# A change to a kernel

A Trainium2 kernel in raw Bass. Each change is traced through the code before it is run; then its result is given, and at the end why.

## The inputs

From the reference program:

~~~python
kernel_name = 'mk_gnn_ffn_d1_gnn_r32_9ae4b2'
~~~

The reference program's inputs, by name, type and shape:

~~~text
x: float32 [3125, 256]
src: int32 [50000]
dst: int32 [50000]
L0_gnn_Wq: float32 [256, 256]
L0_gnn_Wk: float32 [256, 256]
L0_gnn_Wv: float32 [256, 256]
L0_gnn_O_w: float32 [256, 256]
L0_gnn_O_b: float32 [256]
L0_gnn_ln1_w: float32 [256]
L0_gnn_ln1_b: float32 [256]
L0_gnn_f1_w: float32 [256, 512]
L0_gnn_f1_b: float32 [512]
L0_gnn_f2_w: float32 [512, 256]
L0_gnn_f2_b: float32 [256]
L0_gnn_ln2_w: float32 [256]
L0_gnn_ln2_b: float32 [256]
L0_gnn_gru_w_ih: float32 [256, 768]
L0_gnn_gru_w_hh: float32 [256, 768]
L0_gnn_gru_b_ih: float32 [768]
L0_gnn_gru_b_hh: float32 [768]
L0_ffn_Wg: float32 [256, 8]
L0_ffn_bg: float32 [8]
L0_ffn_bias: float32 [8]
L0_ffn_W1: float32 [8, 256, 512]
L0_ffn_b1: float32 [8, 512]
L0_ffn_W2: float32 [8, 512, 256]
L0_ffn_b2: float32 [8, 256]
~~~

## The kernel

This version passes the check below. Parts that the changes do not touch are left out, as marked.

~~~python
import concourse.bass as bass
from concourse import mybir
from contextlib import ExitStack
def gnn_moe_layer(nc, x, src, dst, Wq, Wk, Wv, O_w, O_b, ln1_w, ln1_b, f1_w, f1_b, f2_w, f2_b,
                  ln2_w, ln2_b, w_ih, w_hh, b_ih, b_hh, Wg, bg, gbias, W1, b1, W2, b2, out):
    f32, f16, i32, u32 = mybir.dt.float32, mybir.dt.float16, mybir.dt.int32, mybir.dt.uint32
    ALU, ACT, AX = mybir.AluOpType, mybir.ActivationFunctionType, mybir.AxisListType.X
    ds = bass.ds
    N, D = x.shape
    C = D // 128
    H, DH = 8, 32
    HG = 128 // DH
    G = H // HG
    QB = 448
    NB = -(-N // QB)
    NP = NB * QB
    T = 4
    NT = QB // T
    E = src.shape[0]
    EK = 4
    EG = -(-E // (EK * 128))
    ELAST = E - (EG - 1) * EK * 128
    RING = 8
    NTT = NB * T
    FAR = 1000000
    SPLIT = 512
    F = f1_w.shape[1]
    FT = F // 128
    NE, FE = W1.shape[0], W1.shape[2]
    ET = FE // 128
    SCALE = float(DH) ** -0.5
    EPS = 1e-5
    LAST = N - (NB - 1) * QB
    LROWS = LAST - (T - 1) * NT
    x1_rows = nc.dram_tensor("x1_rows", (NP, D), f32, kind="Internal").ap()
    x1_split = nc.dram_tensor("x1_split", (NP, 2 * D), f16, kind="Internal").ap()
    ctx = ExitStack()
    with ctx:
        def sb(name, shape, dt=f32):
            return ctx.enter_context(nc.sbuf_tensor(name, shape, dt))
        def sem(name):
            return ctx.enter_context(nc.semaphore(name))
        WB = sb("WB", [128, NE * C * FE + NE * ET * D])
# ... lines 44 to 49 left out
        qkv = WB[0:NT, o:o + 2 * 3 * D].rearrange("p (r w) -> p r w", r=2)
        o += 2 * 3 * D
        prod = WB[0:NT, o:o + H * H * DH]
        o += H * H * DH
        scores = WB[0:NT, o:o + H * H]
# ... lines 55 to 57 left out
        WU = C * FE
# ... lines 59 to 61 left out
        RB = sb("RB", [128, RING * EK * 2 * D], f16)
        x1s = RB[0:NT, 0:NTT * 2 * D].rearrange("p (i w d) -> p i w d", i=NTT, w=2)
        WQKV = sb("WQKV", [128, C * 3 * D])
        wqkv = WQKV[:, :].rearrange("p (c w) -> p c w", c=C)
        vecs = WQKV[0:NT, :].rearrange("p (v d) -> p v d", v=6)
# ... lines 67 to 73 left out
        bhh = sb("bhh", [128, 3 * C])
        brz = sb("brz", [128, 2 * C])
        b1s = sb("b1s", [128, NE, ET])
        b2s = sb("b2s", [NE, D])
        Wgs = sb("Wgs", [128, C, NE])
        gb = sb("gb", [NT, 2, NE])
        hT = sb("hT", [128, C, QB])
        yT = [sb(f"yT{l}", [128, 2 * C * QB], f16) for l in range(2)]
        HD = sb("HD", [128, 2 * ET * QB])
        hid16 = HD[:, :].bitcast(f16).rearrange("p (r l f n) -> p r l f n", r=2, l=2, f=ET)
        relu32 = sb("relu32", [128, ET, QB])
        x1 = [HD[0:NT, r * T * D:(r + 1) * T * D].rearrange("p (t d) -> p t d", t=T) for r in range(2)]
        h = sb("h", [NT, T, D])
        acc = sb("acc", [NT, 2 * T * D])
        xd = sb("xd", [NT, T, D])
        x1b = sb("x1b", [NT, T, D])
        gates = sb("gates", [128, 4 * C * QB])
        rT, zT, nT, uT = (gates[:, i * C * QB:(i + 1) * C * QB].rearrange("p (c n) -> p c n", c=C) for i in range(4))
        fh = gates[:, 0:FT * QB].rearrange("p (f n) -> p f n", f=FT)
        attT = nT
        STAGES = 3
        stage = [gates[:, r * WU:(r + 1) * WU] for r in range(STAGES)]
        edge_i = gates[0:EG, 0:2 * EK * 128].bitcast(i32).rearrange("p (w e) -> p w e", w=2)
        edge_f = gates[0:EG, 2 * EK * 128:4 * EK * 128].rearrange("p (w e) -> p w e", w=2)
        ident = sb("ident", [128, 128])
        mean_var = sb("mean_var", [NT, NTT, 2])
        rstd = sb("rstd", [NT, NTT])
        stats = sb("stats", [NT, T, 6])
        halfneg = sb("halfneg", [NT, T])
# ... lines 103 to 119 left out
        before = sb("before", [NTT, NTT])
# ... lines 121 to 133 left out
        combT = sb("combT", [NE, QB])
        iota8 = sb("iota8", [NT, NE])
        dmv = sb("dmv", [NT, T, 2])
        dsd = sb("dsd", [NT, T])
        drs = sb("drs", [NT, T])
        pair = [ctx.enter_context(nc.psum_tensor(f"pair{i}", [128, 2, 512], f32)) for i in range(4)]
        bank = [pair[i // 2][:, i % 2, :] for i in range(8)]
        def by_nodes(p):
            return pair[p][0:NT, :, :].rearrange("p a (u d) -> p (a u) d", u=2)
        S = {}
        for name in ("w_in x_in0 x_in1 x_in2 x_in3 x_in4 x_in5 x_in6 consts pad_set edges_in edges_f edges_tr tables "
                     "hit_done hit_tr rng_done rng_tr ranges "
                     "st_done mv_done pool_ve rstd_done ln_done tr_done tr_act proj qkv_done sc_done ex_done x1_done x1_hi x1_lo x1_stored0 x1_stored1 x1_out chain "
                     "idx_in rows_ready gath0 gath1 gath2 gath3 gath4 gath5 gath6 gath7 onehot_set row_used agg att "
                     "dw_in d_small dw_prep stage_in0 stage_in1 stage_in2 w_hi w_lo "
                     "d_x x1b_in d_hT d_hTe d_ho d_mv d_sd d_h d_f1 d_fT d_f2 d_g1 d_g2 d_tr d_u d_w d_n d_gT d_gn d_x2 d_y d_lg "
                     "d_dd d_ex d_comb d_cT d_cTe d_b2 d_acc0 d_yl d_h1 d_he d_lo d_ye d_acc d_out0 d_out1").split():
            S[name] = sem(name)
        WS = 256.0
        CREDIT = RING * EK
        block = ctx.enter_context(nc.Block())
        def col(t, c, w=1):
            return t[:, c:c + w] if isinstance(c, int) else t[:, ds(c, w)]
        def half(t, b, size):
            return t[:, (b % 2) * size:(b % 2 + 1) * size] if isinstance(b, int) else t[:, ds((b % 2) * size, size)]
        def acc_of(b):
            return half(acc, b, T * D).rearrange("p (t d) -> p t d", t=T)
        def yT_of(l, b):
            return half(yT[l], b, C * QB).rearrange("p (c n) -> p c n", c=C)
        def groups_of(eng, i):
            first = eng.value_load(col(ranges, i), min_val=0, max_val=EG - 1)
            count = eng.value_load(col(ranges, NTT + i), min_val=1, max_val=EG)
            done = eng.value_load(col(ranges, 2 * NTT + i), min_val=0, max_val=(NTT - 1) * EG)
            return first, count, done
        def group(first, n):
            return nc.s_assert_within(first + n, 0, EG - 1, skip_runtime_bounds_check_because="a tile's groups end with the last group")
        @block.sync
        def _(sp):
# ... lines 172 to 195 left out
            for b in range(NB):
                sp.wait_ge(S["x1_done"], T * (b + 1))
                sp.dma_start(x1_rows[b * QB:(b + 1) * QB, :].rearrange("(t p) d -> p t d", p=NT), x1[b % 2]).then_inc(S[f"x1_stored{b % 2}"], 16)
                sp.wait_ge(S["x1_lo"], T * (b + 1))
                sp.dma_start(x1_split[b * QB:(b + 1) * QB, :].rearrange("(t p) d -> p t d", p=NT), x1s[:, b * T:(b + 1) * T, :, :].rearrange("p t w d -> p t (w d)")).then_inc(S["x1_out"], 16)
            for v, a in enumerate((O_b, ln1_w, ln1_b, f2_b, ln2_w, ln2_b)):
                sp.dma_start(vecs[:, v, :], a.partition_broadcast(NT)).then_inc(S["dw_in"], 16)
            sp.wait_ge(S["x1_stored0"], 16 * (NB - NB // 2))
            sp.wait_ge(S["x1_out"], 16 * NB)
            sp.dma_start(xd[:, :, :], x[0:QB, :].rearrange("(t p) d -> p t d", p=NT)).then_inc(S["d_x"], 16)
            sp.dma_start(x1b[:, :, :], x1_rows[0:QB, :].rearrange("(t p) d -> p t d", p=NT)).then_inc(S["x1b_in"], 16)
            sp.wait_ge(S["tables"], 2)
            sp.wait_ge(S["ranges"], 1)
# ... lines 209 to 216 left out
            def load_indices(u, g):
                sp.wait_ge(S["rows_ready"], u + 1)
                sp.wait_ge(S["idx_in"], u * 16 + 16)
                sp.dma_start(idx[:, ds((u % RING) * EK, EK)], src_tab[:, ds(g * EK, EK)]).then_inc(S["idx_in"], 16)
# ... lines 221 to 229 left out
            sp.wait_ge(S["d_out0"], 16 * (NB + 1))
        @block.gpsimd
        def _(pool):
            nc.gpsimd.memset(halfneg[:, :], -0.5).then_inc(S["consts"], 1)
            nc.gpsimd.memset(ident[:, :], 0.0).then_inc(S["consts"], 1)
            nc.gpsimd.memset(before[:, :], 1.0).then_inc(S["consts"], 1)
            nc.gpsimd.memset(eps_t[:, :], EPS).then_inc(S["consts"], 1)
            pool.wait_ge(S["consts"], 4)
            nc.gpsimd.affine_select(out=ident[:, :], in_=ident[:, :], compare_op=ALU.not_equal, fill=1.0, base=0,
                                    pattern=[[-1, 128]], channel_multiplier=1).then_inc(S["consts"], 1)
            nc.gpsimd.affine_select(out=before[:, :], in_=before[:, :], compare_op=ALU.is_gt, fill=0.0, base=0,
                                    pattern=[[1, NTT]], channel_multiplier=-1).then_inc(S["consts"], 1)
            for to, step, base in ((iota8, 1, 0), (lane, 1, 0), (tile_neg, -NT, 0), (tile_lo, NT, 0), (group_no, 1, -EG)):
                nc.gpsimd.iota(to[:, :], pattern=[[step, to.shape[1]]], base=base, channel_multiplier=0,
                               allow_small_or_imprecise_dtypes=True).then_inc(S["consts"], 1)
            for b in range(NB):
                pool.wait_ge(S["mv_done"], T * (b + 1))
                nc.gpsimd.tensor_scalar(ve[:, :], mean_var[:, T * b:T * b + T, 1], EPS, None, ALU.add).then_inc(S["pool_ve"], 1)
                pool.wait_ge(S["pool_ve"], b + 1)
                nc.gpsimd.tensor_tensor(rstd[:, T * b:T * b + T], ve[:, :], halfneg[:, :], ALU.pow).then_inc(S["rstd_done"], 1)
            pool.nop().then_inc(S["rows_ready"], RING)
            pool.wait_ge(S["rstd_done"], NB)
            pool.wait_ge(S["ranges"], 1)
            pool.wait_ge(S["x1_out"], 16 * NB)
            _, count, done = groups_of(pool, NTT - 1)
            rounds = (done + count + (RING - 1)) // RING
            def gathers(m):
                for place in range(RING):
                    u = m * RING + place
                    pool.wait_ge(S["idx_in"], u * 16 + 32)
                    pool.wait_ge(S["row_used"], u * EK + EK)
                    pool.nop(nofuse=True)
                    for k in range(EK):
                        at = (place * EK + k) * 2 * D
                        pool.indirect_dma_start(RB[:, at:at + 2 * D], None, x1_split,
                                                bass.IndirectOffsetOnAxis(ap=idx[:, place * EK + k:place * EK + k + 1], axis=0)).then_inc(S[f"gath{place}"], 16)
                    if place > 0:
                        pool.wait_ge(S[f"gath{place - 1}"], m * (EK * 16) + EK * 16)
                        pool.nop().then_inc(S["rows_ready"], 1)
                    elif not isinstance(m, int):
                        pool.wait_ge(S[f"gath{RING - 1}"], m * (EK * 16))
                        pool.nop().then_inc(S["rows_ready"], 1)
            gathers(0)
            with pool.Fori(0, rounds - 1) as m:
                gathers(m + 1)
            pool.wait_ge(S[f"gath{RING - 1}"], rounds * (EK * 16))
            pool.nop().then_inc(S["rows_ready"], 1)
        @block.scalar
        def _(act):
            def high_part(i):
                act.wait_ge(S["x1_done"], i + 1)
                nc.scalar.copy(x1s[:, i, 0, :], x1[i // T % 2][:, i % T, :]).then_inc(S["x1_hi"], 1)
            def heads(i):
                act.wait_ge(S["sc_done"], i + 1)
                nc.scalar.activation(probs[:, i % 2, :], shifted_s[:, i % 2, :], ACT.Exp, scale=SCALE).then_inc(S["ex_done"], 1)
            for b in range(NB):
                act.wait_ge(S["tr_done"], b + 1)
                if b >= 2:
                    act.wait_ge(S["proj"], T * (b - 1))
                nc.scalar.copy(xnT[:, b % 2, :, :], pair[b % 2][:, :, 0:QB]).then_inc(S["tr_act"], 1)
                for t in range(T):
                    i = T * b + t
                    act.wait_ge(S["proj"], i + 1)
                    if i >= 2:
                        act.wait_ge(S["x1_done"], i - 1)
                    nc.scalar.copy(qkv[:, i % 2, :], pair[2 + i % 2][0:NT, :, :].rearrange("p a n -> p (a n)")[:, 0:3 * D]).then_inc(S["qkv_done"], 1)
                    if i >= 2:
                        high_part(i - 2)
# ... lines 298 to 301 left out
            high_part(NTT - 1)
            act.wait_ge(S["x1_lo"], NTT)
            for j in range(2 * NE):
                act.wait_ge(S[f"stage_in{j % STAGES}"], 16 * (j // STAGES + 1))
# ... lines 306 to 308 left out
            def turned(b, n, to):
                act.wait_ge(S["d_hT"], b * 4 + (n + 1))
                nc.scalar.copy(to, pair[3][:, :, 0:QB]).then_inc(S["d_hTe"], 1)
            def deviation(b, n):
                act.wait_ge(S["d_mv"], b * 3 + (n + 1))
                nc.scalar.activation(dsd[:, :], dmv[:, :, 1], ACT.Sqrt, bias=eps_t[:, 0:1]).then_inc(S["d_sd"], 1)
            def ffn(b):
                act.wait_ge(S["d_f1"], b + 1)
                for f in range(FT):
                    nc.scalar.activation(fh[:, f, :], bank[4 + f][:, 0:QB], ACT.Relu, bias=f1b[:, f:f + 1]).then_inc(S["d_fT"], 1)
            def gate_r(b):
                act.wait_ge(S["d_g1"], b + 1)
                for m in range(C):
                    nc.scalar.activation(rT[:, m, :], pair[2][:, m, 0:QB], ACT.Tanh, bias=brz[:, m:m + 1], scale=0.5).then_inc(S["d_tr"], 1)
            def gate_z(b):
                act.wait_ge(S["d_g2"], b + 1)
                for m in range(C):
                    nc.scalar.activation(zT[:, m, :], pair[2][:, m, 0:QB], ACT.Tanh, bias=brz[:, C + m:C + m + 1], scale=0.5).then_inc(S["d_tr"], 1)
            def gate_n(b):
                act.wait_ge(S["d_w"], b + 1)
                for m in range(C):
                    nc.scalar.activation(nT[:, m, :], uT[:, m, :], ACT.Tanh, bias=bih[:, 2 * C + m:2 * C + m + 1]).then_inc(S["d_n"], 1)
            def y_turned(b):
                act.wait_ge(S["d_hT"], b * 4 + 4)
                nc.scalar.copy(hT[:, :, :], pair[3][:, :, 0:QB])
                nc.scalar.copy(yT_of(0, b), pair[3][:, :, 0:QB]).then_inc(S["d_hTe"], 1)
            def top_exp(b):
                act.wait_ge(S["d_dd"], b + 1)
                nc.scalar.activation(eg[:, :], gap[:, :], ACT.Exp).then_inc(S["d_ex"], 1)
            def comb_turned(b):
                act.wait_ge(S["d_cT"], b + 1)
                nc.scalar.copy(combT[:, :], bank[7][0:NE, 0:QB]).then_inc(S["d_cTe"], 1)
            def relu(b, e):
                for f in range(ET):
                    act.wait_ge(S["d_h1"], b * (NE * ET) + (e * ET + f + 1))
                    if e >= 2 and f == 0:
                        act.wait_ge(S["d_ye"], b * NE + (e - 1))
                    if not (isinstance(b, int) and b == 0 and e == 0):
                        act.wait_ge(S["d_lo"], b * (NE * ET) + ((e - 1) * ET + f + 1))
                    nc.scalar.activation(relu32[:, f, :], bank[f % 2][:, 0:QB], ACT.Relu, bias=b1s[:, e, f:f + 1], scale=1.0 / WS)
                    nc.scalar.activation(hid16[:, e % 2, 0, f, :], bank[f % 2][:, 0:QB], ACT.Relu, bias=b1s[:, e, f:f + 1], scale=1.0 / WS).then_inc(S["d_he"], 1)
            def load_x(b):
                act.wait_ge(S["d_acc0"], b)
                if isinstance(b, int):
                    full = QB if b < NB - 1 else (T - 1) * NT
                    act.dma_start(xd[:, 0:full // NT, :], x[b * QB:b * QB + full, :].rearrange("(t p) d -> p t d", p=NT)).then_inc(S["d_x"], 16)
                    if b == NB - 1:
                        act.dma_start(xd[0:LROWS, T - 1, :], x[b * QB + full:N, :]).then_inc(S["d_x"], 16)
                else:
                    act.dma_start(xd[:, :, :], x[ds(b * QB, QB), :].rearrange("(t p) d -> p t d", p=NT)).then_inc(S["d_x"], 16)
            def load_x1(b):
                act.wait_ge(S["att"], b * 2)
                part = x1_rows[b * QB:(b + 1) * QB, :] if isinstance(b, int) else x1_rows[ds(b * QB, QB), :]
                act.dma_start(x1b[:, :, :], part.rearrange("(t p) d -> p t d", p=NT)).then_inc(S["x1b_in"], 16)
            def store(b):
                act.wait_ge(S["d_acc"], b * NE + NE)
                if isinstance(b, int) and b == NB - 1:
                    full = (T - 1) * NT
                    act.dma_start(out[b * QB:b * QB + full, :].rearrange("(t p) d -> p t d", p=NT), acc_of(b)[:, 0:T - 1, :]).then_inc(S["d_out0"], 16)
                    act.dma_start(out[b * QB + full:N, :], acc_of(b)[0:LROWS, T - 1, :]).then_inc(S["d_out0"], 16)
                else:
                    part = out[b * QB:(b + 1) * QB, :] if isinstance(b, int) else out[ds(b * QB, QB), :]
                    act.dma_start(part.rearrange("(t p) d -> p t d", p=NT), acc_of(b)).then_inc(S["d_out0"], 16)
            def both(x, b, a):
                more = b is not None
                def R(e):
                    if x is not None:
                        relu(x, e)
# ... lines 377 to 420 left out
        def _(dve):
            nlink = [0]
            def link(ins):
                nlink[0] += 1
                ins.then_inc(S["chain"], 1)
                dve.wait_ge(S["chain"], nlink[0])
            nc.vector.memset(edge_i[:, 0, :], 0).then_inc(S["pad_set"], 1)
            nc.vector.memset(edge_i[:, 1, :], FAR).then_inc(S["pad_set"], 1)
            nc.vector.memset(x_in[:, NB - 1, T - 1, :], 0.0).then_inc(S["pad_set"], 1)
            nc.vector.memset(zrow[:, :], 0.0).then_inc(S["pad_set"], 1)
            def low_part(i):
                dve.wait_ge(S["x1_hi"], i + 1)
                nc.vector.tensor_tensor(x1s[:, i, 1, :], x1[i // T % 2][:, i % T, :], x1s[:, i, 0, :], ALU.subtract).then_inc(S["x1_lo"], 1)
            def heads_scores(i):
                r = i % 2
                dve.wait_ge(S["qkv_done"], i + 1)
                q_ = qkv[:, r, 0:D].rearrange("p (h d) -> p h d", h=H).unsqueeze(2).to_broadcast([NT, H, H, DH])
                k_ = qkv[:, r, D:2 * D].rearrange("p (g d) -> p g d", g=H).unsqueeze(1).to_broadcast([NT, H, H, DH])
                link(nc.vector.tensor_tensor(prod.rearrange("p (h g d) -> p h g d", h=H, g=H), q_, k_, ALU.mult))
                link(nc.vector.tensor_reduce(scores, prod.rearrange("p (a d) -> p a d", d=DH), AX, ALU.add))
                link(nc.vector.tensor_reduce(hmax, scores.rearrange("p (h g) -> p h g", h=H), AX, ALU.max))
                nc.vector.tensor_tensor(shifted_s[:, r, :].rearrange("p (h g) -> p h g", h=H), scores.rearrange("p (h g) -> p h g", h=H),
                                        hmax.unsqueeze(2).to_broadcast([NT, H, H]), ALU.subtract).then_inc(S["sc_done"], 1)
            def heads_out(i):
                r = i % 2
                pr = probs[:, r, :].rearrange("p (h g) -> p h g", h=H)
                dve.wait_ge(S["ex_done"], i + 1)
                link(nc.vector.tensor_reduce(hsum, pr, AX, ALU.add))
                link(nc.vector.reciprocal(hinv, hsum))
                link(nc.vector.tensor_tensor(pr, pr, hinv.unsqueeze(2).to_broadcast([NT, H, H]), ALU.mult))
                v_ = qkv[:, r, 2 * D:3 * D].rearrange("p (g d) -> p d g", g=H)
                for h_ in range(H):
                    ins = nc.vector.tensor_tensor(prod.rearrange("p (h d g) -> p h d g", h=H, g=H)[:, h_, :, :], v_,
                                                  pr[:, h_:h_ + 1, :].to_broadcast([NT, DH, H]), ALU.mult)
                link(ins)
                if i % T == 0 and i >= 2 * T:
                    dve.wait_ge(S[f"x1_stored{i // T % 2}"], 16 * (i // T // 2))
                nc.vector.tensor_reduce(x1[i // T % 2][:, i % T, :], prod.rearrange("p (a g) -> p a g", g=H), AX, ALU.add).then_inc(S["x1_done"], 1)
                dve.wait_ge(S["x1_done"], i + 1)
                if i >= 1:
                    low_part(i - 1)
            def ln_block(b):
                r = b % 2
                dve.wait_ge(S[f"x_in{b}"], 32 if b == NB - 1 else 16)
                for t in range(T):
                    nc.vector.bn_stats(stats[:, t, :], x_in[:, b, t, :]).then_inc(S["st_done"], 1)
                dve.wait_ge(S["st_done"], T * (b + 1))
                for t in range(T):
                    nc.vector.bn_aggr(mean_var[:, T * b + t, :], stats[:, t, :]).then_inc(S["mv_done"], 1)
                dve.wait_ge(S["mv_done"], T * (b + 1))
                if b >= 2:
                    dve.wait_ge(S["tr_done"], b - 1)
                dve.wait_ge(S["rstd_done"], b + 1)
                for t in range(T):
                    i = T * b + t
                    nc.vector.tensor_scalar(x_ln[:, r, t, :], x_in[:, b, t, :], mean_var[:, i, 0:1], rstd[:, i:i + 1],
                                            ALU.subtract, ALU.mult).then_inc(S["ln_done"], 1)
            def edge_tables():
                dve.wait_ge(S["edges_in"], 64)
# ... lines 480 to 485 left out
                link(nc.vector.tensor_scalar(not_above[:, :], tile_lo[0:EG, :], dmax[:, 0:1], None, ALU.is_le))
                nc.vector.scalar_tensor_tensor(hit[:, :], tile_lo[0:EG, :], dmin[:, 0:1], not_above[:, :], ALU.is_ge, ALU.mult).then_inc(S["hit_done"], 1)
                dve.wait_ge(S["edges_tr"], 2)
                nc.vector.tensor_copy(src_tab[:, :].rearrange("q (p k) -> q p k", k=EK), bank[6][:, 0:EK * EG].rearrange("q (k p) -> q p k", k=EK)).then_inc(S["tables"], 1)
# ... lines 490 to 496 left out
                link(nc.vector.scalar_tensor_tensor(rng[:, 1:2], rng[:, 0:1], 1.0, rng[:, 1:2], ALU.add, ALU.max))
                nc.vector.tensor_tensor(rng[:, 2:3], rng[:, 1:2], rng[:, 0:1], ALU.subtract).then_inc(S["rng_done"], 1)
                dve.wait_ge(S["rng_tr"], 1)
                nc.vector.tensor_copy(ranges[:, :], bank[5][0:1, 0:3 * NTT]).then_inc(S["ranges"], 1)
# ... lines 501 to 512 left out
            for j in range(2 * NE):
                dve.wait_ge(S["w_hi"], j + 1)
                part = wsplit[:, j % 2, :, j // 2 * WU:(j // 2 + 1) * WU]
                nc.vector.scalar_tensor_tensor(part[:, 1, :], stage[j % STAGES], WS, part[:, 0, :], ALU.mult, ALU.subtract).then_inc(S["w_lo"], 1)
            dve.wait_ge(S["dw_in"], 16 * 11)
            dve.wait_ge(S["d_small"], 16 * 8)
            nc.vector.tensor_tensor(Wih[:, :, 0:2 * D], Wih[:, :, 0:2 * D], Whh[:, :, 0:2 * D], ALU.add).then_inc(S["dw_prep"], 1)
            nc.vector.tensor_tensor(gb[:, 0, :], gb[:, 0, :], gb[:, 1, :], ALU.add).then_inc(S["dw_prep"], 1)
            link(nc.vector.tensor_tensor(brz[:, :], bih[:, 0:2 * C], bhh[:, 0:2 * C], ALU.add))
            nc.vector.tensor_scalar(brz[:, :], brz[:, :], 0.5, None, ALU.mult).then_inc(S["dw_prep"], 1)
            dve.wait_ge(S["dw_prep"], 3)
            dve.wait_ge(S["tables"], 2)
            dve.wait_ge(S["ranges"], 1)
            d_base = nlink[0]
            D_LINKS = 26
            def edges(i):
                first, count, done = groups_of(dve, i)
                with dve.Fori(0, count) as n:
                    u = done + n
                    for k in range(EK):
                        dve.wait_ge(S["row_used"], u * EK + (CREDIT - EK + k + 1))
                        nc.vector.tensor_scalar(onehot[k][:, :], lane[:, :], dst_tab[:, ds(group(first, n) * EK + k, 1)], col(tile_neg, i),
                                                ALU.subtract, ALU.is_equal).then_inc(S["onehot_set"], 1)
            def attend(b, half_):
                if half_ == 0:
                    dve.wait_ge(S["x1b_in"], b * 16 + 16)
                dve.wait_ge(S["agg"], b * T + (2 * half_ + 2))
                ts = slice(2 * half_, 2 * half_ + 2)
                nc.vector.tensor_tensor(h[:, ts, :], x1b[:, ts, :], by_nodes(2)[:, ts, :], ALU.mult).then_inc(S["att"], 1)
            cnt = [0]
            def dl(b, ins):
                cnt[0] += 1
                ins.then_inc(S["chain"], 1)
                dve.wait_ge(S["chain"], b * D_LINKS + (d_base + cnt[0]))
            def bc(v):
                return vecs[:, v:v + 1, :].to_broadcast([NT, T, D])
            s0 = by_nodes(2)
            s1 = by_nodes(3)
            def ln(b, n, src_, dst_):
                for t in range(T):
                    last = nc.vector.bn_stats(stats[:, t, :], src_[:, t, :])
                dl(b, last)
                dve.nop(nofuse=True)
                for t in range(T):
                    last = nc.vector.bn_aggr(dmv[:, t, :], stats[:, t, :])
                last.then_inc(S["d_mv"], 1)
                dve.wait_ge(S["d_sd"], b * 3 + (n + 1))
                dl(b, nc.vector.reciprocal(drs[:, :], dsd[:, :]))
                for t in range(T):
                    last = nc.vector.tensor_scalar(dst_[:, t, :], src_[:, t, :], dmv[:, t, 0:1], drs[:, t:t + 1], ALU.subtract, ALU.mult)
                return last
            def norm1(b):
                dve.wait_ge(S["d_x"], b * 16 + (32 if isinstance(b, int) and b == NB - 1 else 16))
                dve.wait_ge(S["d_ho"], b + 1)
                mvb = mean_var[:, :, :].rearrange("p i v -> p (i v)")
                for t in range(T):
                    last = nc.vector.tensor_scalar(h[:, t, :], xd[:, t, :], col(mvb, b * (2 * T) + 2 * t), col(rstd, b * T + t), ALU.subtract, ALU.mult)
                dl(b, last)
                dl(b, nc.vector.tensor_tensor(h[:, :, :], h[:, :, :], s0, ALU.add))
                dl(b, nc.vector.tensor_tensor(h[:, :, :], h[:, :, :], bc(0), ALU.add))
                dl(b, ln(b, 0, h, h))
                dl(b, nc.vector.tensor_tensor(h[:, :, :], h[:, :, :], bc(1), ALU.mult))
                nc.vector.tensor_tensor(h[:, :, :], h[:, :, :], bc(2), ALU.add).then_inc(S["d_h"], 1)
                dve.wait_ge(S["d_h"], b * 2 + 1)
            def norm2(b):
                dve.wait_ge(S["d_f2"], b + 1)
                dl(b, nc.vector.tensor_tensor(h[:, :, :], h[:, :, :], s0, ALU.add))
                dl(b, nc.vector.tensor_tensor(h[:, :, :], h[:, :, :], bc(3), ALU.add))
                dl(b, ln(b, 1, h, h))
                dl(b, nc.vector.tensor_tensor(h[:, :, :], h[:, :, :], bc(4), ALU.mult))
                nc.vector.tensor_tensor(h[:, :, :], h[:, :, :], bc(5), ALU.add).then_inc(S["d_h"], 1)
            def gru_r(b):
                dve.wait_ge(S["d_g1"], b + 1)
                for m in range(C):
                    last = nc.vector.tensor_scalar(uT[:, m, :], pair[3][:, m, 0:QB], bhh[:, 2 * C + m:2 * C + m + 1], None, ALU.add)
                last.then_inc(S["d_u"], 1)
                dve.wait_ge(S["d_u"], b + 1)
                dve.wait_ge(S["d_tr"], b * 4 + 2)
                dl(b, nc.vector.scalar_tensor_tensor(uT, rT, 1.0, uT, ALU.add, ALU.mult))
            def gru_out(b):
                dve.wait_ge(S["d_g2"], b + 1)
                nc.vector.scalar_tensor_tensor(uT, uT, 0.5, pair[3][:, :, 0:QB], ALU.mult, ALU.add).then_inc(S["d_w"], 1)
                dve.wait_ge(S["d_n"], b * 2 + 2)
                dl(b, nc.vector.tensor_tensor(uT, hT[:, :, :], nT, ALU.subtract))
                dve.wait_ge(S["d_tr"], b * 4 + 4)
                dl(b, nc.vector.scalar_tensor_tensor(uT, zT, 1.0, uT, ALU.add, ALU.mult))
                nc.vector.scalar_tensor_tensor(uT, uT, 0.5, nT, ALU.mult, ALU.add).then_inc(S["d_gT"], 1)
            def residual(b):
                dve.wait_ge(S["d_gn"], b + 1)
                nc.vector.tensor_tensor(xd[:, :, :], xd[:, :, :], s0, ALU.add).then_inc(S["d_x2"], 1)
                dve.wait_ge(S["d_x2"], b + 1)
                ln(b, 2, xd, h).then_inc(S["d_y"], 1)
            def top2(b):
                dve.wait_ge(S["d_lg"], b + 1)
                dl(b, nc.vector.tensor_tensor(lg[:, :, :], bank[6][0:NT, 0:T * NE].rearrange("p (t e) -> p t e", t=T), gb[:, 0:1, :].to_broadcast([NT, T, NE]), ALU.add))
                dve.nop(nofuse=True)
                for t in range(T):
                    last = nc.vector.max(top[:, t, :], lg[:, t, :])
                dl(b, last)
                dve.nop(nofuse=True)
                for t in range(T):
                    last = nc.vector.max_index(topi[:, t, :], top[:, t, :], lg[:, t, :])
                dl(b, last)
                nc.vector.tensor_tensor(gap[:, :], top[:, :, 1], top[:, :, 0], ALU.subtract).then_inc(S["d_dd"], 1)
                dl(b, nc.vector.tensor_copy(topf[:, :, :], topi[:, :, 0:2]))
                for j in range(2):
                    last = nc.vector.tensor_tensor(oh[:, j, :, :], iota8[:, :].unsqueeze(1).to_broadcast([NT, T, NE]),
                                                   topf[:, :, j:j + 1].to_broadcast([NT, T, NE]), ALU.is_equal)
                dve.wait_ge(S["d_ex"], b + 1)
                dl(b, nc.vector.tensor_scalar(w1[:, :], eg[:, :], 1.0, None, ALU.add))
                dl(b, nc.vector.reciprocal(w1[:, :], w1[:, :]))
                dl(b, nc.vector.tensor_tensor(w2[:, :], eg[:, :], w1[:, :], ALU.mult))
                for j, w in enumerate((w1, w2)):
                    last = nc.vector.tensor_tensor(oh[:, j, :, :], oh[:, j, :, :], w[:, :].unsqueeze(2).to_broadcast([NT, T, NE]), ALU.mult)
                dl(b, last)
                nc.vector.tensor_tensor(comb[:, :, :], oh[:, 0, :, :], oh[:, 1, :, :], ALU.add).then_inc(S["d_comb"], 1)
                dve.wait_ge(S["d_comb"], b * 2 + 1)
                nc.vector.tensor_scalar(half(comb_ring, b, T * NE).rearrange("p (t e) -> p t e", t=T), comb[:, :, :], 1.0 / WS, None, ALU.mult).then_inc(S["d_comb"], 1)
            def y_low(b):
                dve.wait_ge(S["d_hTe"], b * 4 + 4)
                nc.vector.tensor_tensor(yT_of(1, b), pair[3][:, :, 0:QB], yT_of(0, b), ALU.subtract).then_inc(S["d_yl"], 1)
            def hidden_low(b, e):
                for f in range(ET):
                    dve.wait_ge(S["d_he"], b * (NE * ET) + (e * ET + f + 1))
                    nc.vector.tensor_tensor(hid16[:, e % 2, 1, f, :], relu32[:, f, :], hid16[:, e % 2, 0, f, :], ALU.subtract).then_inc(S["d_lo"], 1)
            def biases(b):
                dve.wait_ge(S["d_b2"], b + 1)
                if not isinstance(b, int) or b >= 2:
                    dve.wait_ge(S["d_out0"], b * 16 - 16)
                    dve.nop(nofuse=True)
                nc.vector.tensor_tensor(acc_of(b), xd[:, :, :], s1, ALU.add).then_inc(S["d_acc0"], 1)
            def combine(b, e):
                if e == 0:
                    dve.wait_ge(S["d_acc0"], b + 1)
                dve.wait_ge(S["d_ye"], b * NE + (e + 1))
                to = acc_of(b)
                for t in range(T):
                    w = comb_ring[:, (b % 2) * (T * NE) + t * NE + e:(b % 2) * (T * NE) + t * NE + e + 1] if isinstance(b, int) else comb_ring[:, ds((b % 2) * (T * NE) + (t * NE + e), 1)]
                    last = nc.vector.scalar_tensor_tensor(to[:, t, :], by_nodes(1)[:, t, :], w, to[:, t, :], ALU.mult, ALU.add)
                last.then_inc(S["d_acc"], 1)
                dve.wait_ge(S["d_acc"], b * NE + (e + 1))
            def both(x, b, a):
                cnt[0] = 0
                def A(e):
                    if x is not None:
                        combine(x, e)
                def L(e):
                    if x is not None:
                        hidden_low(x, e)
                def P(stage_):
                    if b is not None:
                        stage_(b)
                L(0)
                L(1)
                P(norm1)
                A(0)
                L(2)
                A(1)
                L(3)
                P(norm2)
                A(2)
                L(4)
                A(3)
                P(gru_r)
                L(5)
                P(gru_out)
                A(4)
                L(6)
                P(residual)
                A(5)
# ... lines 683 to 707 left out
        def _(pe):
# ... lines 709 to 722 left out
            for b in range(NB):
                if b == 0:
                    edge_tables()
                pe.wait_ge(S["ln_done"], T * (b + 1))
                if b >= 2:
                    pe.wait_ge(S["tr_act"], b - 1)
                for c in range(C):
                    for t in range(T):
                        last = nc.tensor.transpose(bank[2 * (b % 2) + c][:, t * NT:(t + 1) * NT], x_ln[:, b % 2, t, c * 128:(c + 1) * 128], ident[0:NT, 0:NT])
                last.then_inc(S["tr_done"], 1)
                pe.wait_ge(S["w_in"], 48)
                pe.wait_ge(S["tables"], 2)
                pe.wait_ge(S["ranges"], 1)
                pe.wait_ge(S["tr_act"], b + 1)
                for t in range(T):
                    i = T * b + t
                    if i >= 2:
                        pe.wait_ge(S["qkv_done"], i - 1)
                    for lo, hi in ((0, SPLIT), (SPLIT, 3 * D)):
                        for c in range(C):
                            last = nc.tensor.matmul(pair[2 + i % 2][0:NT, lo // SPLIT, 0:hi - lo], xnT[:, b % 2, c, t * NT:(t + 1) * NT], wqkv[:, c, lo:hi],
                                                    start=(c == 0), stop=(c == C - 1))
                    last.then_inc(S["proj"], 1)
            pe.nop().then_inc(S["row_used"], CREDIT)
            pe.wait_ge(S["dw_prep"], 3)
            pe.wait_ge(S["qkv_done"], NTT)
            pe.wait_ge(S["pad_set"], 4)
            def edges(i, t):
                first, count, done = groups_of(pe, i)
                to = by_nodes(2)[:, t, :]
                nc.tensor.matmul(to, zrow[:, 0:NT], zrow[:, :], start=True, stop=False)
                with pe.Fori(0, count) as n:
                    u = done + n
                    for k in range(EK):
                        if k == 0:
                            pe.wait_ge(S["rows_ready"], u + (RING + 1))
                        pe.wait_ge(S["onehot_set"], u * EK + (k + 1))
                        for w in range(2):
                            last = nc.tensor.matmul(to, onehot[k][:, :], RB[:, ds((u % RING) * (EK * 2 * D) + (2 * k + w) * D, D)], start=False, stop=False)
                        last.then_inc(S["row_used"], 1)
                nc.tensor.matmul(to, zrow[:, 0:NT], zrow[:, :], start=False, stop=True).then_inc(S["agg"], 1)
            s0 = by_nodes(2)
            s1 = by_nodes(3)
            def by_rows(dst_, lhsT, rhs, steps, done):
                for t in range(T):
                    for c in range(steps):
                        last = nc.tensor.matmul(dst_[:, t, :], lhsT[:, c, t * NT:(t + 1) * NT], rhs[:, c, :], start=(c == 0), stop=(c == steps - 1))
                last.then_inc(S[done], 1)
            def by_features(to, w, lo, rhs):
                for c in range(C):
                    last = nc.tensor.matmul(to[:, 0:QB], w[:, c, lo:lo + 128], rhs[:, c, :], start=(c == 0), stop=(c == C - 1))
                return last
            def turned():
                for c in range(C):
                    for t in range(T):
                        last = nc.tensor.transpose(pair[3][:, c, t * NT:(t + 1) * NT], h[:, t, c * 128:(c + 1) * 128], ident[0:NT, 0:NT])
                last.then_inc(S["d_hT"], 1)
            def att_turned(b):
                pe.wait_ge(S["att"], b * 2 + 2)
                if not (isinstance(b, int) and b == 0):
                    pe.wait_ge(S["d_acc0"], b)
                turned()
            def project(b):
                pe.wait_ge(S["d_hTe"], b * 4 + 1)
                by_rows(s0, attT, Ow, C, "d_ho")
            def h_turned(b, n):
                pe.wait_ge(S["d_h"], b * 2 + n)
                turned()
            def ffn_up(b):
                pe.wait_ge(S["d_hTe"], b * 4 + 2)
                for f in range(FT):
                    last = by_features(bank[4 + f], F1, f * 128, hT)
                last.then_inc(S["d_f1"], 1)
            def ffn_down(b):
                pe.wait_ge(S["d_fT"], b * FT + FT)
                by_rows(s0, fh, F2, FT, "d_f2")
            def gru_r(b):
                pe.wait_ge(S["d_hTe"], b * 4 + 3)
                for m in range(C):
                    by_features(bank[4 + m], Wih, m * 128, hT)
                for m in range(C):
                    last = by_features(bank[6 + m], Whh, (2 * C + m) * 128, hT)
                last.then_inc(S["d_g1"], 1)
            def gru_z(b):
                pe.wait_ge(S["d_tr"], b * 4 + 2)
                for m in range(C):
                    by_features(bank[4 + m], Wih, (C + m) * 128, hT)
                pe.wait_ge(S["d_u"], b + 1)
                for m in range(C):
                    last = by_features(bank[6 + m], Wih, (2 * C + m) * 128, hT)
                last.then_inc(S["d_g2"], 1)
            def gru_turned(b):
                pe.wait_ge(S["d_gT"], b + 1)
                for t in range(T):
                    for c in range(C):
                        last = nc.tensor.transpose(s0[:, t, c * 128:(c + 1) * 128], uT[:, c, t * NT:(t + 1) * NT], ident[:, :])
                last.then_inc(S["d_gn"], 1)
            def y_turned(b):
                pe.wait_ge(S["d_y"], b + 1)
                turned()
            def gate(b):
                pe.wait_ge(S["d_hTe"], b * 4 + 4)
                pe.wait_ge(S["d_yl"], b + 1)
                for t in range(T):
                    for c in range(C):
                        last = nc.tensor.matmul(bank[6][0:NT, t * NE:(t + 1) * NE], hT[:, c, t * NT:(t + 1) * NT], Wgs[:, c, :], start=(c == 0), stop=(c == C - 1))
                last.then_inc(S["d_lg"], 1)
            def comb_turned(b):
                pe.wait_ge(S["d_comb"], b * 2 + 2)
                for t in range(T):
                    last = nc.tensor.transpose(bank[7][0:NE, t * NT:(t + 1) * NT], comb[:, t, :], ident[0:NT, 0:NT])
                last.then_inc(S["d_cT"], 1)
            def out_biases(b):
                pe.wait_ge(S["d_cTe"], b + 1)
                for t in range(T):
                    last = nc.tensor.matmul(s1[:, t, :], combT[:, t * NT:(t + 1) * NT], b2s[:, :], start=True, stop=True)
                last.then_inc(S["d_b2"], 1)
            PARTS = ((0, 0), (0, 1), (1, 0))
            def up(b, e):
                for f in range(ET):
                    if f >= 2 or e >= 1:
                        pe.wait_ge(S["d_he"], b * (NE * ET) + (e * ET + f - 1))
                    for n, (wl, yl) in enumerate(PARTS):
                        for c in range(C):
                            last = nc.tensor.matmul(bank[f % 2][:, 0:QB], W1s[wl][:, e, c, f * 128:(f + 1) * 128], yT_of(yl, b)[:, c, :],
                                                    start=(n == 0 and c == 0), stop=(n == len(PARTS) - 1 and c == C - 1))
                    last.then_inc(S["d_h1"], 1)
            def down(b, e):
                pe.wait_ge(S["d_lo"], b * (NE * ET) + (e + 1) * ET)
                if not (e == 0 and isinstance(b, int) and b == 0):
                    pe.wait_ge(S["d_acc"], b * NE + e)
                for t in range(T):
                    for n, (hl, wl) in enumerate(PARTS):
                        for f in range(ET):
                            last = nc.tensor.matmul(by_nodes(1)[:, t, :], hid16[:, e % 2, hl, f, t * NT:(t + 1) * NT], W2s[wl][:, e, f, :],
                                                    start=(n == 0 and f == 0), stop=(n == len(PARTS) - 1 and f == ET - 1))
                last.then_inc(S["d_ye"], 1)
            def both(x, b, a):
                def U(e):
                    if x is not None:
                        up(x, e)
                def D_(e):
                    if x is not None:
                        down(x, e)
                def P(stage, *args):
                    if b is not None:
                        stage(b, *args)
                def G(t):
                    if a is not None:
                        edges(a * T + t, t)
# ... lines 873 to 913 left out
_INS = ['x', 'src', 'dst'] + ['L0_gnn_' + n for n in ('Wq', 'Wk', 'Wv', 'O_w', 'O_b', 'ln1_w', 'ln1_b', 'f1_w', 'f1_b', 'f2_w', 'f2_b',
        'ln2_w', 'ln2_b', 'gru_w_ih', 'gru_w_hh', 'gru_b_ih', 'gru_b_hh')] + ['L0_ffn_' + n for n in ('Wg', 'bg', 'bias', 'W1', 'b1', 'W2', 'b2')]
def kernel(**inputs):
# ... lines 917 to 922 left out
    for name in _INS:
        a = _np.ascontiguousarray(inputs[name])
        arrays[f"in_{name}_dram"] = a
        args.append(nc.dram_tensor(f"in_{name}_dram", a.shape, _mybir.dt.from_np(a.dtype), kind="ExternalInput").ap())
    args.append(nc.dram_tensor("out_0_dram", inputs["x"].shape, _mybir.dt.float32, kind="ExternalOutput").ap())
# ... lines 928 to 931 left out
~~~

## The check

Each version is built for the chip and then run in the instruction-level simulator with its race detector on. The run must end, and the outputs must be finite and agree with the reference within bounds. A version can fail by a data race, a semaphore race, a deadlock, NaN or inf, wrong values, a read of memory that it has not written, or a refusal by the build. The simulator fills memory that was never written with NaN and refuses most reads of bytes that still belong to an earlier tile.

## Change 1, to the kernel above

~~~diff
--- before.py
+++ after.py
@@ -83,10 +83,13 @@
         hid16 = HD[:, :].bitcast(f16).rearrange("p (r l f n) -> p r l f n", r=2, l=2, f=ET)
         relu32 = sb("relu32", [128, ET, QB])
         x1 = [HD[0:NT, r * T * D:(r + 1) * T * D].rearrange("p (t d) -> p t d", t=T) for r in range(2)]
+        xo = sb("xo", [NT, T, D])
         h = sb("h", [NT, T, D])
         acc = sb("acc", [NT, 2 * T * D])
-        xd = sb("xd", [NT, T, D])
-        x1b = sb("x1b", [NT, T, D])
+        xd_x1b = sb("xd_x1b", [NT, 2 * T * D])
+        xd = xd_x1b[:, 0:T * D].rearrange("p (t d) -> p t d", t=T)
+        x1b = xd_x1b[:, T * D:].rearrange("p (t d) -> p t d", t=T)
+        qk = [a[:, :].rearrange("p (h g d) -> p h g d", h=H, g=H) for a in (acc, xd_x1b)]
         gates = sb("gates", [128, 4 * C * QB])
         rT, zT, nT, uT = (gates[:, i * C * QB:(i + 1) * C * QB].rearrange("p (c n) -> p c n", c=C) for i in range(4))
         fh = gates[:, 0:FT * QB].rearrange("p (f n) -> p f n", f=FT)
@@ -143,7 +146,7 @@
         S = {}
         for name in ("w_in x_in0 x_in1 x_in2 x_in3 x_in4 x_in5 x_in6 consts pad_set edges_in edges_f edges_tr tables "
                      "hit_done hit_tr rng_done rng_tr ranges "
-                     "st_done mv_done pool_ve rstd_done ln_done tr_done tr_act proj qkv_done sc_done ex_done x1_done x1_hi x1_lo x1_stored0 x1_stored1 x1_out chain "
+                     "st_done mv_done pool_ve rstd_done ln_done tr_done tr_act proj qkv_done qk_done qk_used sc_done ex_done x1_done x1_hi x1_lo x1_stored0 x1_stored1 x1_out chain "
                      "idx_in rows_ready gath0 gath1 gath2 gath3 gath4 gath5 gath6 gath7 onehot_set row_used agg att "
                      "dw_in d_small dw_prep stage_in0 stage_in1 stage_in2 w_hi w_lo "
                      "d_x x1b_in d_hT d_hTe d_ho d_mv d_sd d_h d_f1 d_fT d_f2 d_g1 d_g2 d_tr d_u d_w d_n d_gT d_gn d_x2 d_y d_lg "
@@ -242,11 +245,23 @@
             for to, step, base in ((iota8, 1, 0), (lane, 1, 0), (tile_neg, -NT, 0), (tile_lo, NT, 0), (group_no, 1, -EG)):
                 nc.gpsimd.iota(to[:, :], pattern=[[step, to.shape[1]]], base=base, channel_multiplier=0,
                                allow_small_or_imprecise_dtypes=True).then_inc(S["consts"], 1)
-            for b in range(NB):
+            def deviations(b):
                 pool.wait_ge(S["mv_done"], T * (b + 1))
                 nc.gpsimd.tensor_scalar(ve[:, :], mean_var[:, T * b:T * b + T, 1], EPS, None, ALU.add).then_inc(S["pool_ve"], 1)
                 pool.wait_ge(S["pool_ve"], b + 1)
                 nc.gpsimd.tensor_tensor(rstd[:, T * b:T * b + T], ve[:, :], halfneg[:, :], ALU.pow).then_inc(S["rstd_done"], 1)
+            deviations(0)
+            deviations(1)
+            for i in range(NTT):
+                r = i % 2
+                pool.wait_ge(S["qkv_done"], i + 1)
+                if i >= 2:
+                    pool.wait_ge(S["qk_used"], i - 1)
+                q_ = qkv[:, r, 0:D].rearrange("p (h d) -> p h d", h=H).unsqueeze(2).to_broadcast([NT, H, H, DH])
+                k_ = qkv[:, r, D:2 * D].rearrange("p (g d) -> p g d", g=H).unsqueeze(1).to_broadcast([NT, H, H, DH])
+                nc.gpsimd.tensor_tensor(qk[r], q_, k_, ALU.mult).then_inc(S["qk_done"], 1)
+                if i % T == 0 and i > 0 and i // T + 1 < NB:
+                    deviations(i // T + 1)
             pool.nop().then_inc(S["rows_ready"], RING)
             pool.wait_ge(S["rstd_done"], NB)
             pool.wait_ge(S["ranges"], 1)
@@ -433,11 +448,9 @@
                 nc.vector.tensor_tensor(x1s[:, i, 1, :], x1[i // T % 2][:, i % T, :], x1s[:, i, 0, :], ALU.subtract).then_inc(S["x1_lo"], 1)
             def heads_scores(i):
                 r = i % 2
-                dve.wait_ge(S["qkv_done"], i + 1)
-                q_ = qkv[:, r, 0:D].rearrange("p (h d) -> p h d", h=H).unsqueeze(2).to_broadcast([NT, H, H, DH])
-                k_ = qkv[:, r, D:2 * D].rearrange("p (g d) -> p g d", g=H).unsqueeze(1).to_broadcast([NT, H, H, DH])
-                link(nc.vector.tensor_tensor(prod.rearrange("p (h g d) -> p h g d", h=H, g=H), q_, k_, ALU.mult))
-                link(nc.vector.tensor_reduce(scores, prod.rearrange("p (a d) -> p a d", d=DH), AX, ALU.add))
+                dve.wait_ge(S["qk_done"], i + 1)
+                nc.vector.tensor_reduce(scores.rearrange("p (h g) -> p h g", h=H), qk[r], AX, ALU.add).then_inc(S["qk_used"], 1)
+                dve.wait_ge(S["qk_used"], i + 1)
                 link(nc.vector.tensor_reduce(hmax, scores.rearrange("p (h g) -> p h g", h=H), AX, ALU.max))
                 nc.vector.tensor_tensor(shifted_s[:, r, :].rearrange("p (h g) -> p h g", h=H), scores.rearrange("p (h g) -> p h g", h=H),
                                         hmax.unsqueeze(2).to_broadcast([NT, H, H]), ALU.subtract).then_inc(S["sc_done"], 1)
@@ -449,10 +462,8 @@
                 link(nc.vector.reciprocal(hinv, hsum))
                 link(nc.vector.tensor_tensor(pr, pr, hinv.unsqueeze(2).to_broadcast([NT, H, H]), ALU.mult))
                 v_ = qkv[:, r, 2 * D:3 * D].rearrange("p (g d) -> p d g", g=H)
-                for h_ in range(H):
-                    ins = nc.vector.tensor_tensor(prod.rearrange("p (h d g) -> p h d g", h=H, g=H)[:, h_, :, :], v_,
-                                                  pr[:, h_:h_ + 1, :].to_broadcast([NT, DH, H]), ALU.mult)
-                link(ins)
+                link(nc.vector.tensor_tensor(prod.rearrange("p (h d g) -> p h d g", h=H, g=H), v_.unsqueeze(1).to_broadcast([NT, H, DH, H]),
+                                             pr.unsqueeze(2).to_broadcast([NT, H, DH, H]), ALU.mult))
                 if i % T == 0 and i >= 2 * T:
                     dve.wait_ge(S[f"x1_stored{i // T % 2}"], 16 * (i // T // 2))
                 nc.vector.tensor_reduce(x1[i // T % 2][:, i % T, :], prod.rearrange("p (a g) -> p a g", g=H), AX, ALU.add).then_inc(S["x1_done"], 1)
@@ -524,7 +535,7 @@
             dve.wait_ge(S["tables"], 2)
             dve.wait_ge(S["ranges"], 1)
             d_base = nlink[0]
-            D_LINKS = 26
+            D_LINKS = 22
             def edges(i):
                 first, count, done = groups_of(dve, i)
                 with dve.Fori(0, count) as n:
@@ -548,7 +559,7 @@
                 return vecs[:, v:v + 1, :].to_broadcast([NT, T, D])
             s0 = by_nodes(2)
             s1 = by_nodes(3)
-            def ln(b, n, src_, dst_):
+            def moments(b, n, src_):
                 for t in range(T):
                     last = nc.vector.bn_stats(stats[:, t, :], src_[:, t, :])
                 dl(b, last)
@@ -556,31 +567,35 @@
                 for t in range(T):
                     last = nc.vector.bn_aggr(dmv[:, t, :], stats[:, t, :])
                 last.then_inc(S["d_mv"], 1)
+                dve.wait_ge(S["d_mv"], b * 3 + (n + 1))
+            def weighted_norm(b, n, w):
+                moments(b, n, h)
+                for t in range(T):
+                    last = nc.vector.scalar_tensor_tensor(h[:, t, :], h[:, t, :], dmv[:, t, 0:1], vecs[:, w, :], ALU.subtract, ALU.mult)
                 dve.wait_ge(S["d_sd"], b * 3 + (n + 1))
                 dl(b, nc.vector.reciprocal(drs[:, :], dsd[:, :]))
                 for t in range(T):
-                    last = nc.vector.tensor_scalar(dst_[:, t, :], src_[:, t, :], dmv[:, t, 0:1], drs[:, t:t + 1], ALU.subtract, ALU.mult)
-                return last
+                    last = nc.vector.scalar_tensor_tensor(h[:, t, :], h[:, t, :], drs[:, t:t + 1], vecs[:, w + 1, :], ALU.mult, ALU.add)
+                last.then_inc(S["d_h"], 1)
+                dve.wait_ge(S["d_h"], b * 2 + (n + 1))
+            def norm_x(b):
+                dve.wait_ge(S["d_x"], b * 16 + (32 if isinstance(b, int) and b == NB - 1 else 16))
+                mvb = mean_var[:, :, :].rearrange("p i v -> p (i v)")
+                for t in range(T):
+                    last = nc.vector.tensor_scalar(xo[:, t, :], xd[:, t, :], col(mvb, b * (2 * T) + 2 * t), col(rstd, b * T + t), ALU.subtract, ALU.mult)
+                dl(b, last)
+                dl(b, nc.vector.tensor_tensor(xo[:, :, :], xo[:, :, :], bc(0), ALU.add))
             def norm1(b):
-                dve.wait_ge(S["d_x"], b * 16 + (32 if isinstance(b, int) and b == NB - 1 else 16))
                 dve.wait_ge(S["d_ho"], b + 1)
-                mvb = mean_var[:, :, :].rearrange("p i v -> p (i v)")
-                for t in range(T):
-                    last = nc.vector.tensor_scalar(h[:, t, :], xd[:, t, :], col(mvb, b * (2 * T) + 2 * t), col(rstd, b * T + t), ALU.subtract, ALU.mult)
-                dl(b, last)
-                dl(b, nc.vector.tensor_tensor(h[:, :, :], h[:, :, :], s0, ALU.add))
-                dl(b, nc.vector.tensor_tensor(h[:, :, :], h[:, :, :], bc(0), ALU.add))
-                dl(b, ln(b, 0, h, h))
-                dl(b, nc.vector.tensor_tensor(h[:, :, :], h[:, :, :], bc(1), ALU.mult))
-                nc.vector.tensor_tensor(h[:, :, :], h[:, :, :], bc(2), ALU.add).then_inc(S["d_h"], 1)
-                dve.wait_ge(S["d_h"], b * 2 + 1)
+                dl(b, nc.vector.tensor_tensor(h[:, :, :], xo[:, :, :], s0, ALU.add))
+                weighted_norm(b, 0, 1)
+            def add_bias2(b):
+                dve.wait_ge(S["d_hT"], b * 4 + 2)
+                dl(b, nc.vector.tensor_tensor(h[:, :, :], h[:, :, :], bc(3), ALU.add))
             def norm2(b):
                 dve.wait_ge(S["d_f2"], b + 1)
                 dl(b, nc.vector.tensor_tensor(h[:, :, :], h[:, :, :], s0, ALU.add))
-                dl(b, nc.vector.tensor_tensor(h[:, :, :], h[:, :, :], bc(3), ALU.add))
-                dl(b, ln(b, 1, h, h))
-                dl(b, nc.vector.tensor_tensor(h[:, :, :], h[:, :, :], bc(4), ALU.mult))
-                nc.vector.tensor_tensor(h[:, :, :], h[:, :, :], bc(5), ALU.add).then_inc(S["d_h"], 1)
+                weighted_norm(b, 1, 4)
             def gru_r(b):
                 dve.wait_ge(S["d_g1"], b + 1)
                 for m in range(C):
@@ -601,7 +616,12 @@
                 dve.wait_ge(S["d_gn"], b + 1)
                 nc.vector.tensor_tensor(xd[:, :, :], xd[:, :, :], s0, ALU.add).then_inc(S["d_x2"], 1)
                 dve.wait_ge(S["d_x2"], b + 1)
-                ln(b, 2, xd, h).then_inc(S["d_y"], 1)
+                moments(b, 2, xd)
+                dve.wait_ge(S["d_sd"], b * 3 + 3)
+                dl(b, nc.vector.reciprocal(drs[:, :], dsd[:, :]))
+                for t in range(T):
+                    last = nc.vector.tensor_scalar(h[:, t, :], xd[:, t, :], dmv[:, t, 0:1], drs[:, t:t + 1], ALU.subtract, ALU.mult)
+                last.then_inc(S["d_y"], 1)
             def top2(b):
                 dve.wait_ge(S["d_lg"], b + 1)
                 dl(b, nc.vector.tensor_tensor(lg[:, :, :], bank[6][0:NT, 0:T * NE].rearrange("p (t e) -> p t e", t=T), gb[:, 0:1, :].to_broadcast([NT, T, NE]), ALU.add))
@@ -663,10 +683,12 @@
                     if b is not None:
                         stage_(b)
                 L(0)
+                P(norm_x)
                 L(1)
                 P(norm1)
                 A(0)
                 L(2)
+                P(add_bias2)
                 A(1)
                 L(3)
                 P(norm2)
~~~

### Trace

1. Hunks in order.
 - `xo` is added. `xd` and `x1b` become views of `xd_x1b`, and `qk[0]`, `qk[1]` are views of `acc` and `xd_x1b`.
 - Semaphores `qk_done`, `qk_used` are added.
 - GpSimd: the rstd loop becomes `deviations`, interleaved with the q·k products.
 - DVE `heads_scores`: the multiply is removed and the reduce reads `qk[r]`.
 - DVE `heads_out`: eight multiplies become one.
 - `D_LINKS` goes from 26 to 22.
 - `ln` is split into `moments` and `weighted_norm`; `norm_x` and `add_bias2` are split off; `residual` is written out.
 - `both` calls `norm_x` after `L(0)` and `add_bias2` after `L(2)`.

2. Shapes. H*H*DH = 8*8*32 = 2048. With D = 256 and T = 4, `acc` has 2*T*D = 2048 columns, and so has `xd_x1b`. NB = 7 (x_in0 to x_in6), NTT = 28, NT = 112. `xo` adds 4*256*4 = 4096 bytes per partition. FE = 512 and NE = 8 (inferred) put WB at 64 KiB, RB at 32, and the printed rest with the weights near 95. With `xo` that is under 200 of about 208 KiB. Some declarations are left out, so no exact sum can be formed.

3. Can late users of `acc`, `xd`, `x1b` collide with the products? The SP load of `xd` comes after `sp.wait_ge(S["x1_out"], 16 * NB)`. That follows x1_done 28, which DVE raises after waiting `qk_used` for each tile, itself after `qk_done`. So the last product (i = 27, in `xd_x1b`) has been written and read. `acc` is next written by DVE in `biases`, later in its own stream.

4. Product ring. At i = 0 and 1 GpSimd writes fresh halves. At i = 2 it waits qk_used >= 1, which is tile 0's reduce complete. At i = 27 it waits >= 26, tile 25's reduce, the same half. Each semaphore has one incrementing engine. DVE waits qk_done i+1 and then qk_used i+1 before `hmax` reads `scores`, so the read-after-write has its semaphore, which the Trainium skill requires even within VectorE.

5. `qkv` half reuse: the removed `dve.wait_ge(S["qkv_done"], i + 1)` guarded q, k and also v. v is now covered by qk_done, since GpSimd waited qkv_done i+1 first. ACT rewrites the half at i after x1_done >= i-1, that is after heads_out(i-2), which follows qk_done(i-2). GpSimd's reads of the old half are therefore complete.

6. Operand legality. q_ and k_ have three free dims, as the DVE form had, and all three operands are in SBUF, so the GpSimd ban on PSUM is not touched. The reduce takes (h g d) to (h g) along X. The merged multiply has v steps (0, 1, 32) and pr steps (8, 0, 1), giving prod[h,d,g] = v[g,d]*pr[h,g], as before. All start at partition 0.

7. Without the linked multiply, can reduce(1) overwrite `scores` while subtract(0) reads it? Both are on VectorE, strict FIFO by the Trainium skill. The hazard that it measures there is a read after a write. Here the later instruction's writes follow the earlier one's streamed reads, and a `qk_done` wait stands between. `prod` is rewritten only after DVE waited x1_done of the previous tile.

8. Deviation order. Blocks 0 and 1 come first, then after product i = 4 block 2, i = 8 block 3, up to i = 20 block 6; i = 24 gives 7 < 7, false. All seven are covered, so `rstd_done` reaches NB. `ve` reuse: the next mv_done values come after DVE waited rstd_done of the block before.

9. Deadlock question: `deviations(2)` needs product 4, which needs qkv_done 5 (x1_done >= 3) and qk_used >= 3. DVE's `ln_block(2)` must therefore stand after heads_out(2), and before heads_scores(5), since product 5 queues behind the deviation. The DVE calling loop is left out. A call at the turn from block 1's first tile, with heads_out one tile behind, satisfies both. Nothing printed contradicts it.

10. Links per block. norm_x 2; norm1 1 + stats 1 + reciprocal 1 = 3; add_bias2 1; norm2 3; gru_r 1; gru_out 2; residual 2; top2 8 (lg, max, max_index, topf, w1, reciprocal, w2, last). The total is 22, equal to `D_LINKS`. The old count was 7+6+1+2+2+8 = 26, so the method agrees. `d_base` is taken from `nlink`, so the changed head links adjust it.

11. `weighted_norm`. (h - mean)*w, then *rstd + bias. The vecs order is O_b, ln1_w, ln1_b, f2_b, ln2_w, ln2_b, so indices 1/2 and 4/5 are right. `dmv` is read after the wait on d_mv b*3+n+1. `drs` is read after its `dl` wait, which also follows the first four h writes in the queue. d_h counts b*2+1 and b*2+2, matching `h_turned(b, n)`.

12. `norm_x` writes only `xo`, so `h` with the attention still being transposed is untouched. It waits d_x and uses the same `mean_var` and `rstd`. (x_norm + O_b) + s0 is the same sum reordered. `norm1` overwrites `h` after d_ho, which follows `att_turned`.
 Could the earlier d_x wait lock? `load_x(b)` waits d_acc0 >= b, raised by `biases` of block b-1. ACT's place for it is left out. It must not stand behind relu(2), whose d_lo comes from `L(1)`; no printed line puts it there.

13. `add_bias2` writes `h` after d_hT b*4+2, the second `turned` of the block, so the FFN input is transposed before the bias lands. Only `ffn_down`'s sum needs the bias, and norm2 adds s0 after it. Could this wait lock? d_hT +2 needs d_h b*2+1 from `norm1`, already issued. PE needs `h_turned` before down(2) (waits A(1)) and before up(4) (needs L(3)). That order is left out.

14. `residual`: moments over xd, then d_sd b*3+3, reciprocal linked, d_y. The d_mv wait of 3 matches the act side. The norm1 and norm2 PSUM reads of s0 still precede d_h, which gates PE's next writes to pair 2.

15. Weighing. No printed line gives a race, a wrong value or a bad count. The riskiest new access is GpSimd writing `qk[1]` over `xd_x1b`, closed by `sp.wait_ge(S["x1_out"], 16 * NB)`. The remaining risk is a lock in left-out call orders (steps 9, 12, 13), with space a lesser one. The forecast is a pass.

Verdict before the run: it passes the check (chance of passing: 84 in 100).

### Result

The version failed with a data race.

~~~text
RaceCondition: Single-core race (core 0)
WRITE(WB) without proper synchronization with prior op READ(WB) which is DVE instruction #47, but this WRITE is only synchronized with DVE instructions through #46.
Prior Instruction I-2185 : DVE TensorTensor wait:S[chain]>=8 out=[dt.float32@WB_set+14784:[[16384, 112], [1, 64]]] in=[dt.float32@WB_set+14592:[[16384, 112], [1, 64]], dt.float32@WB_set+14912:[[16384, 112], [1, 8], [0, 8]]] op=AluOpType.subtract  update:S[sc_done]++1
Current Instruction I-2187 : DVE TensorReduce wait:S[qk_done]>=2 out=[dt.float32@WB_set+14592:[[16384, 112], [1, 64]]] in=[dt.float32@xd_x1b_set:[[2048, 112], [32, 64], [1, 32]]] op=AluOpType.add axis=AxisListType.X  update:S[qk_used]++1
~~~

## Trying a fix

Step 7 of the trace asked about this overlap and wrongly cleared it. I-2185 is tile 0's subtract, DVE instruction #47, reading `scores` at WB offset 14592 and raising `sc_done`. I-2187 is tile 1's reduce, waiting `qk_done` >= 2 and writing the same 64 columns. Its synchronization reaches only #46, the linked `hmax` reduce of tile 0. Before the change, `link` on the q·k multiply waited for a DVE instruction after the subtract, so it also covered that read. The change removed the link; `qk_done` is raised by GpSimd and says nothing of the subtract. The repair needs completion of the previous subtract before the reduce. `sc_done` >= i says exactly that and leaves the link counts alone. `hmax` needs no further wait, since its write follows the `qk_used` wait.

~~~diff
--- before.py
+++ after.py
@@ -449,4 +449,6 @@
             def heads_scores(i):
                 r = i % 2
+                if i >= 1:
+                    dve.wait_ge(S["sc_done"], i)
                 dve.wait_ge(S["qk_done"], i + 1)
                 nc.vector.tensor_reduce(scores.rearrange("p (h g) -> p h g", h=H), qk[r], AX, ALU.add).then_inc(S["qk_used"], 1)
~~~

At tile i the new wait takes `sc_done` from subtract i-1, already issued on the same engine, so it cannot lock, and the next increment comes after it. No link is added, so `d_base` and the 22 links stay right, and no space is used. The remaining risk is a fault hidden behind this early stop: the left-out call orders around `deviations`, `norm_x` and `add_bias2`. The other printed reuses have waits, which favours a pass. Chance of passing: 88 in 100.

The patched version passed the check.

The run confirms that the added wait closes the race and that the check finds no other fault behind it; the patched version was not run on a chip. The patch cures the fault and keeps the whole change. It gives up only letting a tile's reduce start before the previous subtract completes. For i >= 2 `heads_out`'s links likely give that order already; the calls are left out. A wait on `sc_done` >= i + 1 straight after the subtract would also serve.

## Why change 1 failed

DVE program order alone does not count as order for this check; that comes from the message. The Trainium skill gives VectorE a strict FIFO queue on its PSUM page; its VectorE page describes a drain after every op and measures staleness for a read after a write. For a write after a read that does not settle whether a chip would be harmed.

The trace in hindsight. Step 7 asked exactly the right question and closed it wrongly. It said "the later instruction's writes follow the earlier one's streamed reads, and a `qk_done` wait stands between." The first half took FIFO issue for completion, and leaned on a measured case of a read after a write, which does not show that a write after a read is safe. The second half took any wait for a relevant one. For i = 1 GpSimd's product waits on `qkv_done` 2 and, because of `if i >= 2`, on no `qk_used`; the DVE events behind it, such as `mv_done` and `ln_done` from `ln_block`, come before the subtract.

Step 15's "No printed line gives a race" was therefore false as well: the subtract carries only `.then_inc(S["sc_done"], 1)`, and no printed DVE line waited on `sc_done`. The calling loop is left out; that no `heads_out` with its `ex_done` wait and links stands between the two instructions comes from the message. Step 5 weighed one wait that went with the removed lines, `qkv_done`; the one inside `link` was left to step 7.

Step 10's count of 22 holds on a recount, and the patched version leaves it unchanged. The run also shows that the call orders that steps 9, 12 and 13 left open do not lock.

To carry over. When a linked instruction is removed or moved off an engine, list every earlier instruction on that engine that its completion wait covered. Off TensorE, for each buffer that one of them reads and a later instruction writes, or that one of them writes and a later instruction reads or writes, check that a wait or an explicit drain still stands between, the wait reached through the earlier instruction's own increment or that of a later compute instruction on its engine.
